# Deeper operand prefetch in the shared projection, and the one-hot selection matrices of the edge aggregation built on ScalarE instead of VectorE

A Trainium2 kernel in raw Bass, reviewed for correctness before it was run.

## The reference

~~~python
import numpy as np
import jax
import jax.numpy as jnp
def _softmax(x, axis=-1):
    return jax.nn.softmax(x, axis=axis)
def _gelu(x):
    return jax.nn.gelu(x, approximate=True)
def _silu(x):
    return jax.nn.silu(x)
def _sigmoid(x):
    return jax.nn.sigmoid(x)
def _layernorm(x, axis=-1, eps=1e-05):
    m = jnp.mean(x, axis=axis, keepdims=True)
    v = jnp.var(x, axis=axis, keepdims=True)
    return (x - m) / jnp.sqrt(v + eps)
def _scatter_add(tgt, idx, src, axis=0):
    return tgt.at[idx].add(src)
def _segment_sum(src, seg, n):
    return jax.ops.segment_sum(src, seg, n)
kernel_name = 'mk_gnn_ffn_d2_gnn_r16_4626be'
def setup_inputs(seed: int=0):
    np.random.seed(seed)
    _w = jnp.asarray
    def _rec_inputs():
        import jax
        import jax.numpy as jnp
        _gk = jax.random.key(seed)
        x = -0.0003713 + 1 * jax.random.normal(jax.random.fold_in(_gk, 1), (3125, 256), jnp.float32)
        _s = jax.random.randint(jax.random.fold_in(_gk, 2), (25000,), 0, 3125, jnp.int32)
        _d = jax.random.randint(jax.random.fold_in(_gk, 3), (25000,), 0, 3125, jnp.int32)
        _loop = jnp.arange(3125, dtype=jnp.int32)
        src = jnp.concatenate([_s, _d, _loop])
        dst = jnp.concatenate([_d, _s, _loop])
        _o = jnp.argsort(dst, stable=True)
        src = src[_o]
        dst = dst[_o]
        return (x, src, dst)
    x, src, dst = _rec_inputs()
    def _L0_gnn_setup():
        import jax, jax.numpy as jnp
        import numpy as np
        N, E, D_IN, D_OUT = (3125, 100000, 256, 256)
        key = jax.random.key(seed)
        k1, k2, k3, k4, k5, k6 = jax.random.split(key, 6)
        x = jax.random.normal(k1, (N, D_IN), dtype=jnp.float32)
        edge_index = jax.random.randint(k2, (2, E), 0, N, dtype=jnp.int64)
        s = 1.0 / np.sqrt(D_IN)
        W1 = jax.random.uniform(k3, (D_OUT, D_IN), minval=-s, maxval=s, dtype=jnp.float32)
        b1 = jax.random.uniform(k4, (D_OUT,), minval=-s, maxval=s, dtype=jnp.float32)
        W2 = jax.random.uniform(k5, (D_OUT, D_IN), minval=-s, maxval=s, dtype=jnp.float32)
        b2 = jax.random.uniform(k6, (D_OUT,), minval=-s, maxval=s, dtype=jnp.float32)
        return {'x': x, 'W1': W1, 'b1': b1, 'W2': W2, 'b2': b2, 'edge_index': edge_index}
    _L0_gnn_all = _L0_gnn_setup()
    _L0_gnn_in = {k: v for k, v in _L0_gnn_all.items() if k in ('W1', 'b1', 'W2', 'b2')}
    del _L0_gnn_all
    def _L0_ffn_setup():
        import jax, jax.numpy as jnp
        import numpy as np
        TOP_K = 2
        LN_EPS = 1e-05
        key = jax.random.key(seed)
        ks = jax.random.split(key, 8)
        B, S, D, E, H = (16, 1024, 256, 8, 1024)
        x = jax.random.normal(ks[0], (B, S, D), dtype=jnp.float32)
        Wr = jax.random.normal(ks[1], (D, E), dtype=jnp.float32) * 0.1
        br = jnp.zeros((E,), dtype=jnp.float32)
        ln_g = jnp.ones((E, D), dtype=jnp.float32)
        ln_b = jnp.zeros((E, D), dtype=jnp.float32)
        W1 = jax.random.normal(ks[2], (E, D, H), dtype=jnp.float32) * (1.0 / np.sqrt(D))
        b1 = jnp.zeros((E, H), dtype=jnp.float32)
        W2 = jax.random.normal(ks[3], (E, H, D), dtype=jnp.float32) * (1.0 / np.sqrt(H))
        b2 = jnp.zeros((E, D), dtype=jnp.float32)
        return {'x': x, 'Wr': Wr, 'br': br, 'ln_g': ln_g, 'ln_b': ln_b, 'W1': W1, 'b1': b1, 'W2': W2, 'b2': b2}
    _L0_ffn_all = _L0_ffn_setup()
    _L0_ffn_in = {k: v for k, v in _L0_ffn_all.items() if k in ('Wr', 'br', 'ln_g', 'ln_b', 'W1', 'b1', 'W2', 'b2')}
    del _L0_ffn_all
    def _L1_gnn_setup():
        import jax, jax.numpy as jnp
        import numpy as np
        N_NODES = 3125
        N_EDGES = 50000
        IN_F = 256
        HEADS = 8
        D = 32
        ALPHA_SLOPE = 0.2
        EPS = 1e-16
        key = jax.random.key(seed)
        k1, k2, k3, k4, k5 = jax.random.split(key, 5)
        x = jax.random.normal(k1, (N_NODES, IN_F), dtype=jnp.float32)
        W = jax.random.normal(k2, (HEADS, IN_F, D), dtype=jnp.float32) * 0.05
        a = jax.random.normal(k3, (HEADS, 5 * D), dtype=jnp.float32) * 0.05
        src = jax.random.randint(k4, (N_EDGES,), 0, N_NODES, dtype=jnp.int32)
        dst = jax.random.randint(k5, (N_EDGES,), 0, N_NODES, dtype=jnp.int32)
        return {'x': x, 'W': W, 'a': a, 'src': src, 'dst': dst}
    _L1_gnn_all = _L1_gnn_setup()
    _L1_gnn_in = {k: v for k, v in _L1_gnn_all.items() if k in ('W', 'a')}
    del _L1_gnn_all
    def _L1_ffn_setup():
        import jax, jax.numpy as jnp
        import numpy as np
        B, S, H, F, E, K = (8, 256, 256, 512, 16, 2)
        EPS = 1e-05
        key = jax.random.key(seed)
        ks = jax.random.split(key, 9)
        sc = 0.02
        return {'x': jax.random.normal(ks[0], (B, S, H), dtype=jnp.float32), 'gate_w': jax.random.normal(ks[1], (H, E), dtype=jnp.float32) * sc, 'gate_b': jnp.zeros((E,), dtype=jnp.float32), 'w1': jax.random.normal(ks[2], (E, H, F), dtype=jnp.float32) * sc, 'b1': jnp.zeros((E, F), dtype=jnp.float32), 'w2': jax.random.normal(ks[3], (E, F, H), dtype=jnp.float32) * sc, 'b2': jnp.zeros((E, H), dtype=jnp.float32), 'gamma': jnp.ones((H,), dtype=jnp.float32), 'beta': jnp.zeros((H,), dtype=jnp.float32)}
    _L1_ffn_all = _L1_ffn_setup()
    _L1_ffn_in = {k: v for k, v in _L1_ffn_all.items() if k in ('gate_w', 'gate_b', 'w1', 'b1', 'w2', 'b2', 'gamma', 'beta')}
    del _L1_ffn_all
    return {'x': x, 'src': src, 'dst': dst, 'L0_gnn_W1': _L0_gnn_in['W1'], 'L0_gnn_b1': _L0_gnn_in['b1'], 'L0_gnn_W2': _L0_gnn_in['W2'], 'L0_gnn_b2': _L0_gnn_in['b2'], 'L0_ffn_Wr': _L0_ffn_in['Wr'], 'L0_ffn_br': _L0_ffn_in['br'], 'L0_ffn_ln_g': _L0_ffn_in['ln_g'], 'L0_ffn_ln_b': _L0_ffn_in['ln_b'], 'L0_ffn_W1': _L0_ffn_in['W1'], 'L0_ffn_b1': _L0_ffn_in['b1'], 'L0_ffn_W2': _L0_ffn_in['W2'], 'L0_ffn_b2': _L0_ffn_in['b2'], 'L1_gnn_W': _L1_gnn_in['W'], 'L1_gnn_a': _L1_gnn_in['a'], 'L1_ffn_gate_w': _L1_ffn_in['gate_w'], 'L1_ffn_gate_b': _L1_ffn_in['gate_b'], 'L1_ffn_w1': _L1_ffn_in['w1'], 'L1_ffn_b1': _L1_ffn_in['b1'], 'L1_ffn_w2': _L1_ffn_in['w2'], 'L1_ffn_b2': _L1_ffn_in['b2'], 'L1_ffn_gamma': _L1_ffn_in['gamma'], 'L1_ffn_beta': _L1_ffn_in['beta']}
def reference(x, src, dst, L0_gnn_W1, L0_gnn_b1, L0_gnn_W2, L0_gnn_b2, L0_ffn_Wr, L0_ffn_br, L0_ffn_ln_g, L0_ffn_ln_b, L0_ffn_W1, L0_ffn_b1, L0_ffn_W2, L0_ffn_b2, L1_gnn_W, L1_gnn_a, L1_ffn_gate_w, L1_ffn_gate_b, L1_ffn_w1, L1_ffn_b1, L1_ffn_w2, L1_ffn_b2, L1_ffn_gamma, L1_ffn_beta):
    import jax
    import jax.numpy as jnp
    def _L0_gnn_ref(x, W1, b1, W2, b2, edge_index):
        import jax, jax.numpy as jnp
        import numpy as np
        N, E, D_IN, D_OUT = (3125, 100000, 256, 256)
        dst = edge_index[0]
        nbr = edge_index[1]
        n = x.shape[0]
        agg = jax.ops.segment_sum(x[nbr], dst, num_segments=n)
        cnt = jax.ops.segment_sum(jnp.ones((nbr.shape[0],), x.dtype), dst, num_segments=n)
        mean = agg / jnp.maximum(cnt, 1.0)[:, None]
        return x @ W1.T + b1 + mean @ W2.T + b2
    def _L0_ffn_ref(x, Wr, br, ln_g, ln_b, W1, b1, W2, b2):
        import jax, jax.numpy as jnp
        import numpy as np
        TOP_K = 2
        LN_EPS = 1e-05
        B, S, D = x.shape
        N = B * S
        xt = x.reshape(N, D)
        logits = xt @ Wr + br
        probs = jax.nn.softmax(logits, axis=-1)
        top_p, top_idx = jax.lax.top_k(probs, TOP_K)
        weights = top_p / top_p.sum(axis=-1, keepdims=True)
        mu = xt.mean(axis=-1, keepdims=True)
        var = ((xt - mu) ** 2).mean(axis=-1, keepdims=True)
        xn = (xt - mu) * jax.lax.rsqrt(var + LN_EPS)
        xe = xn[None, :, :] * ln_g[:, None, :] + ln_b[:, None, :]
        h = jax.nn.gelu(jnp.einsum('end,edh->enh', xe, W1) + b1[:, None, :], approximate=False)
        y = jnp.einsum('enh,ehd->end', h, W2) + b2[:, None, :]
        y_tok = jnp.transpose(y, (1, 0, 2))
        sel = jnp.take_along_axis(y_tok, top_idx[:, :, None], axis=1)
        out = (weights[:, :, None] * sel).sum(axis=1)
        return out.reshape(B, S, D)
    def _L1_gnn_ref(x, W, a, src, dst):
        import jax, jax.numpy as jnp
        import numpy as np
        N_NODES = 3125
        N_EDGES = 50000
        IN_F = 256
        HEADS = 8
        D = 32
        ALPHA_SLOPE = 0.2
        EPS = 1e-16
        n = x.shape[0]
        h = jnp.einsum('ni,hio->nho', x, W)
        hs = h[src]
        hd = h[dst]
        diff = hd - hs
        a1, a2, a3, a4, a5 = jnp.split(a, 5, axis=1)
        lin = jnp.einsum('ehd,hd->eh', hs, a1) + jnp.einsum('ehd,hd->eh', hd, a2) + jnp.einsum('ehd,hd->eh', diff, a3) + jnp.einsum('ehd,hd->eh', jnp.abs(diff), a4) + jnp.einsum('ehd,hd->eh', hs * hd, a5)
        alpha = jnp.where(lin > 0, lin, ALPHA_SLOPE * lin)
        mx = jax.ops.segment_max(alpha, src, num_segments=n)
        e = jnp.exp(alpha - mx[src])
        s = jax.ops.segment_sum(e, src, num_segments=n)
        att = e / (s[src] + EPS)
        out = jax.ops.segment_sum(att[..., None] * hd, src, num_segments=n)
        return out.reshape(n, HEADS * D)
    def _L1_ffn_ref(x, gate_w, gate_b, w1, b1, w2, b2, gamma, beta):
        import jax, jax.numpy as jnp
        import numpy as np
        B, S, H, F, E, K = (8, 256, 256, 512, 16, 2)
        EPS = 1e-05
        gate_logits = x @ gate_w + gate_b
        topk_vals, topk_idx = jax.lax.top_k(gate_logits, K)
        topk_w = jax.nn.softmax(topk_vals, axis=-1)
        h = jax.nn.relu(jnp.einsum('bsh,ehf->bsef', x, w1) + b1)
        expert_out = jnp.einsum('bsef,efh->bseh', h, w2) + b2
        sel = jnp.take_along_axis(expert_out, topk_idx[:, :, :, None], axis=2)
        moe = jnp.sum(topk_w[..., None] * sel, axis=2)
        y = x + moe
        mu = jnp.mean(y, axis=-1, keepdims=True)
        var = jnp.var(y, axis=-1, keepdims=True)
        return (y - mu) / jnp.sqrt(var + EPS) * gamma + beta
    edge_index = jnp.stack([src, dst])
    x = x + _L0_gnn_ref(_layernorm(x, axis=-1), L0_gnn_W1, L0_gnn_b1, L0_gnn_W2, L0_gnn_b2, edge_index)
    x = x + _L0_ffn_ref(_layernorm(x, axis=-1)[None], L0_ffn_Wr, L0_ffn_br, L0_ffn_ln_g, L0_ffn_ln_b, L0_ffn_W1, L0_ffn_b1, L0_ffn_W2, L0_ffn_b2)[0]
    x = x + _L1_gnn_ref(_layernorm(x, axis=-1), L1_gnn_W, L1_gnn_a, src, dst)
    x = x + _L1_ffn_ref(_layernorm(x, axis=-1)[None], L1_ffn_gate_w, L1_ffn_gate_b, L1_ffn_w1, L1_ffn_b1, L1_ffn_w2, L1_ffn_b2, L1_ffn_gamma, L1_ffn_beta)[0]
    return x
_drawn_inputs = setup_inputs
def setup_inputs(seed=0):
    import zlib
    import numpy as np
    out = dict(_drawn_inputs(seed))
    spreads = {'L0_ffn_br': (0.0, 0.1),
     'L0_ffn_ln_g': (1.0, 0.2),
     'L0_ffn_ln_b': (0.0, 0.1),
     'L0_ffn_b1': (0.0, 0.1),
     'L0_ffn_b2': (0.0, 0.1),
     'L1_ffn_gate_b': (0.0, 0.296),
     'L1_ffn_b1': (0.0, 0.8),
     'L1_ffn_b2': (0.0, 0.1),
     'L1_ffn_gamma': (1.0, 0.2),
     'L1_ffn_beta': (0.0, 0.1)}
    factors = {}
    for name, (base, spread) in spreads.items():
        noise = np.random.default_rng([zlib.crc32(name.encode()), seed]).standard_normal(out[name].shape)
        drawn = base * np.exp(spread * noise) if base else spread * noise
        out[name] = jnp.asarray(drawn.astype(out[name].dtype))
    for name, factor in factors.items():
        out[name] = (out[name] * factor).astype(out[name].dtype)
    return out
~~~

## The kernel before

This version passed the check below.

Parts that the change does not touch are left out, as marked.

~~~python
import concourse.bass as bass
from concourse import mybir
from contextlib import ExitStack
F32 = mybir.dt.float32
BF16 = mybir.dt.bfloat16
FP16 = mybir.dt.float16
I32 = mybir.dt.int32
ALU = mybir.AluOpType
ACT = mybir.ActivationFunctionType
AX = mybir.AxisListType.X
P = 128
N, D, E = 3125, 256, 53125
KD = D // P
NT = -(-N // P)
TAIL = N - (NT - 1) * P
NR = NT * P
BINS = NT + 1
EC = -(-E // P)
Q = (E + NT * (P - 1)) // P
HALF = 10
SLOTS = 2 * HALF
PAIRS = SLOTS // 2
Q = -(-Q // SLOTS) * SLOTS
QP = -(-Q // 16) * 16
NOWHERE = QP * P
MID = N // 2
HEADS, HD = 8, 32
HPART = HD // KD
HROW = D + HEADS
DEPTH = 4
PIECE = 13
NP = EC // PIECE
NEG = -1.0e38
SLOPE = 0.2
ROWG = EC // 4
TOP = 2
FEW = 4
LAYERS = (dict(name="L0", experts=8, hidden=1024), dict(name="L1", experts=16, hidden=512))
for layer in LAYERS:
    layer["blocks"] = (TOP * N + layer["experts"] * (P - 1)) // P
class Names:
# ... lines 42 to 54 left out
    def sb(self, name, shape, dt=F32):
        return self.ctx.enter_context(self.nc.sbuf_tensor(f"{self.stage}_{name}", shape, dt))
    def ps(self, name, dt=F32):
        return self.ctx.enter_context(self.nc.psum_tensor(f"{self.stage}_{name}", [P, 512], dt))
    def gather_sem(self, name):
        return Names.whole.enter_context(self.nc.semaphore(f"{self.stage}_{name}"))
    def sem(self, name):
        self.sems.append(self.ctx.enter_context(self.nc.semaphore(f"{self.stage}_{name}")))
# ... lines 63 to 72 left out
class Norm:
    GROUP = 5
    MINE = 3
    def __init__(self, m, tag):
# ... lines 77 to 86 left out
        self.scaled = m.sem(f"{tag}_scaled")
    def over_tiles(self, eng, first, last, step):
        with eng.Fori(0, NT // self.GROUP) as i:
            for j in range(first, last):
# ... lines 91 to 94 left out
    def moments(self, nc, ve):
# ... lines 96 to 107 left out
        ve.drain()
        nc.vector.scalar_tensor_tensor(self.shift[:, :], self.mean[:, :], -1.0, self.scale[:, :], ALU.mult, ALU.mult).then_inc(self.scaled, 1)
    def vector(self, nc, ve, x, z, done):
        self.over_tiles(ve, 0, self.GROUP, lambda t: self.count(nc, x, t))
# ... lines 112 to 128 left out
def constants(nc, c):
    with Names(nc, "const") as m:
# ... lines 131 to 134 left out
        with nc.Block() as block:
            @block.gpsimd
            def _(pool):
# ... lines 138 to 141 left out
                nc.gpsimd.memset(c["upto"][:, :], 1.0).then_inc(made, 1)
                nc.gpsimd.memset(c["ones"][:, :], 1.0).then_inc(made, 1)
                pool.wait_ge(made, 6)
                nc.gpsimd.affine_select(out=c["ident"][:, :], in_=c["ident"][:, :], compare_op=ALU.not_equal, fill=1.0,
# ... lines 146 to 160 left out
            def _(ve):
# ... lines 162 to 167 left out
                nc.vector.tensor_copy(c["before_b"][:, :], c["before"][:, :])
                nc.vector.tensor_copy(c["ones_b"][:, :], c["ones"][:, :]).then_inc(copied, 1)
                ve.wait_ge(copied, 1)
def sort_edges(nc, c, e, src, dst, low_d, slot_d):
    with Names(nc, "sort") as m:
# ... lines 173 to 231 left out
        with nc.Block() as block:
# ... lines 233 to 269 left out
            def _(act):
# ... lines 271 to 286 left out
                with act.Fori(0, EC // 4) as i:
                    for s in range(4):
# ... lines 289 to 292 left out
                        if s % 2 == 0:
                            nc.scalar.activation(src_hot[:, s, :], lane_of[:, s, :], ACT.Copy, scale=low1_f[:, bass.ds(k, 1)])
                        nc.scalar.activation(dst_hot[:, s, :], lane_of[:, s, :], ACT.Copy, scale=dst_f[:, bass.ds(k, 1)]).then_inc(scaled, 1)
            @block.tensor
            def _(pe):
# ... lines 298 to 314 left out
                total = prior_v[:, EC, :]
                nc.tensor.matmul(ps_x[:, 0:BINS], c["ones"][:, :], total, start=True, stop=True)
                nc.tensor.matmul(ps_x[:, BINS:2 * BINS], c["before"][:, :], total, start=True, stop=True)
                nc.tensor.matmul(ps_x[0:BINS, 2 * BINS:2 * BINS + 1], total, c["ones"][:, 0:1], start=True, stop=True).then_inc(sums_done, 1)
                pe.wait_ge(tcol_ready, 1)
                nc.tensor.matmul(ps[3][0:BINS, 0:1], c["upto"][0:BINS, 0:BINS], tcol_f[:, :], start=True, stop=True).then_inc(tcum_done, 1)
                pe.wait_ge(past_ready, 1)
                nc.tensor.matmul(ps[2][:, 0:QP], c["ones"][0:NT, :], past[0:NT, :], start=True, stop=True).then_inc(tile_done, 1)
                pe.sem_inc(looked, DEPTH)
                with pe.Fori(0, NP // DEPTH) as i:
# ... lines 325 to 352 left out
                for g in range(-(-QP // P)):
                    n = min(P, QP - g * P)
                    last = nc.tensor.transpose(ps_x[0:n, g * P:(g + 1) * P], e["slot_src"][:, g * P:g * P + n], c["ident"][:, :])
                last.then_inc(slots_turned, 1)
            @block.vector
            def _(ve):
# ... lines 359 to 379 left out
                ve.drain()
                nc.vector.tensor_tensor(in_tile[:, :, :], tile_col[:, :].unsqueeze(2).to_broadcast([P, EC, BINS]),
                                        c["count_b"][:, 0:BINS].unsqueeze(1).to_broadcast([P, EC, BINS]), ALU.is_equal)
                ve.drain()
                with ve.Fori(0, NP // 2) as i:
                    for s in range(2):
                        ve.wait_ge(counted, 2 * i + s + 1)
                        nc.vector.tensor_tensor(same[:, s, :].rearrange("p (c e) -> p c e", e=P),
                                                low_col[:, bass.ds((2 * i + s) * PIECE, PIECE)].unsqueeze(2).to_broadcast([P, PIECE, P]),
                                                c["count_b"][:, :].unsqueeze(1).to_broadcast([P, PIECE, P]), ALU.is_equal).then_inc(hot_ready, 1)
                ve.wait_ge(kept, 2 + NP)
                with ve.Fori(0, BINS) as t:
# ... lines 392 to 412 left out
                ve.drain()
                nc.vector.tensor_tensor(prior_v[:, 0:EC, :], prior_v[:, 0:EC, :], start[:, :].unsqueeze(1).to_broadcast([P, EC, BINS]),
                                        ALU.add).then_inc(first_ready, 1)
                ve.wait_ge(tcum_done, 1)
# ... lines 417 to 422 left out
                def compare(piece, s):
                    nc.vector.tensor_scalar(lane_hot[:, s, :], low_b[:, s, :], c["lane_f"][:, 0:1], None, ALU.is_equal).then_inc(lane_ready, 1)
                    nc.vector.tensor_tensor(same[:, s, :].rearrange("p (c e) -> p c e", e=P),
                                            low_b[:, s, :].rearrange("p (c e) -> p c e", e=P),
                                            low_col[:, bass.ds(piece * PIECE, PIECE)].unsqueeze(2).to_broadcast([P, PIECE, P]),
                                            ALU.is_equal).then_inc(same_ready, 1)
                def split(piece, s):
                    ve.wait_ge(high_ready, piece + 1)
                    ve.sem_inc(tick, 1)
                    nc.vector.tensor_tensor(rest[:, s, :], prior_v[:, bass.ds(piece * PIECE, PIECE), :].rearrange("p c t -> p (c t)"),
                                            high[:, s, :], ALU.subtract).then_inc(rest_ready, 1)
                def pick(piece, s):
                    ve.wait_ge(looked, DEPTH + piece + 1)
                    ve.sem_inc(tick, 1)
# ... lines 437 to 448 left out
                for s in range(DEPTH):
                    if s >= lag:
                        pick(s - lag, s - lag)
                    look(s, s, 16)
                with ve.Fori(1, NP // DEPTH) as i:
                    for s in range(DEPTH):
                        pick(DEPTH * i + s - lag, (s - lag) % DEPTH)
                        look(DEPTH * i + s, s, 16 * i + 16)
                for n in range(NP - lag, NP):
                    pick(n, n % DEPTH)
                ve.drain()
                nc.vector.tensor_copy(pos_i[:, :], pos[:, :])
# ... lines 461 to 467 left out
                with ve.Fori(0, EC // 4) as i:
                    for s in range(4):
                        k = 4 * i + s
                        ve.wait_ge(placed, 4 * i + s + 1)
                        nc.vector.tensor_scalar(chunk_hot[:, s, :], c["count_h"][:, :], pos_q[:, bass.ds(k, 1)], None, ALU.is_equal)
                        if s % 2:
                            nc.vector.tensor_scalar(src_hot[:, s, :], c["count_h"][:, 0:P], pos_r[:, bass.ds(k, 1)], low1_f[:, bass.ds(k, 1)], ALU.is_equal, ALU.mult)
                        nc.vector.tensor_scalar(lane_of[:, s, :], c["count_h"][:, 0:P], pos_r[:, bass.ds(k, 1)], None, ALU.is_equal).then_inc(place_ready, 1)
                ve.wait_ge(all_placed, 1)
                nc.vector.tensor_scalar(e["slot_src"][:, :], ps_src[:, 0:QP], -1.0, None, ALU.add).then_inc(slots_ready, 1)
                nc.vector.tensor_scalar(e["slot_dst"][:, :], ps_dst[:, 0:QP], float(MID), None, ALU.add)
                ve.wait_ge(slots_turned, 1)
# ... lines 480 to 482 left out
                last.then_inc(rows_kept, 1)
                nc.vector.scalar_tensor_tensor(e["slot_node"][:, :], tile_f[:, :], float(P), e["slot_src"][:, :], ALU.mult, ALU.add).then_inc(end, 1)
                ve.wait_ge(end, 1)
class Project:
    def __init__(self, m, chunks, width):
# ... lines 488 to 495 left out
        self.tick = m.sem("project_tick")
    def over_tiles(self, eng, step, tiles=NT):
        with eng.Fori(0, tiles // 2) as i:
            for s in range(2):
                step(2 * i + s, s)
        for t in range(tiles // 2 * 2, tiles):
            step(t, t % 2)
    def tensor(self, nc, pe, ident, weight):
        pe.sem_inc(self.product, 2)
        pe.sem_inc(self.turn_done, 2)
# ... lines 506 to 512 left out
        def multiply(t, s):
# ... lines 514 to 516 left out
            for j in range(self.chunks):
                last = nc.tensor.matmul(self.out_ps[s][:, 0:self.width], self.turned[:, s, j * P:(j + 1) * P], weight(j),
                                        start=(j == 0), stop=(j == self.chunks - 1))
            last.then_inc(self.product, 1)
        def step(t, s):
            turn(t + 1, 1 - s)
            multiply(t, s)
        turn(0, 0)
        self.over_tiles(pe, step, NT - 1)
        multiply(NT - 1, (NT - 1) % 2)
    def scalar(self, nc, act, keep=None):
        act.sem_inc(self.copied, 2)
        def copy(t, s):
            act.wait_ge(self.turn_done, 2 + t + 1)
            act.wait_ge(self.product, t + 1)
            act.sem_inc(self.tick, 1)
            nc.scalar.activation(self.turned[:, s, :], self.turned_ps[s][:, 0:self.chunks * P], ACT.Copy).then_inc(self.copied, 1)
        def store(t, s):
            act.wait_ge(self.product, 2 + t + 1)
            act.sem_inc(self.tick, 1)
            nc.scalar.activation(keep(t), self.out_ps[s][:, 0:self.width], ACT.Copy).then_inc(self.used, 1)
        if keep is None:
            self.over_tiles(act, copy)
            return
        act.sem_inc(self.used, 2)
        def step(t, s):
            copy(t + 1, 1 - s)
            store(t, s)
        copy(0, 0)
        self.over_tiles(act, step, NT - 1)
        store(NT - 1, (NT - 1) % 2)
    def vector(self, ve, bring, use=None):
        def fetch(t, s):
            ve.wait_ge(self.turn_done, t + 1)
            ve.sem_inc(self.tick, 1)
            bring(t, self.staged[:, s, :]).then_inc(self.brought, 1)
        if use is None:
            self.over_tiles(ve, fetch)
            return
        ve.sem_inc(self.used, 2)
        def finish(t, s):
            ve.wait_ge(self.product, 2 + t + 1)
            ve.sem_inc(self.tick, 1)
            use(t, self.out_ps[s][:, 0:self.width]).then_inc(self.used, 1)
        def step(t, s):
            fetch(t + 1, 1 - s)
            finish(t, s)
        fetch(0, 0)
        self.over_tiles(ve, step, NT - 1)
        finish(NT - 1, (NT - 1) % 2)
def first_norm(nc, x_in, x, z_d):
    with Names(nc, "norm0") as m:
        z = m.sb("z", [P, NT, D])
        norm = Norm(m, "ln")
        cleared, loaded, normed, stored = m.sem("cleared"), m.sem("loaded"), m.sem("normed"), m.sem("stored")
        with nc.Block() as block:
            @block.sync
            def _(sp):
                sp.wait_ge(cleared, 1)
                load_nodes(sp, x, x_in, loaded)
                sp.wait_ge(normed, 2)
                sp.dma_start(rows(z_d, 0, NT), z[:, :, :]).then_inc(stored, 16)
                sp.wait_ge(stored, 16)
            @block.vector
            def _(ve):
                nc.vector.memset(x[:, NT - 1, :], 0.0).then_inc(cleared, 1)
                ve.wait_ge(loaded, 32)
                norm.vector(nc, ve, x, z, normed)
                ve.wait_ge(stored, 16)
            @block.scalar
            def _(act):
                norm.scalar(nc, act, x, z, normed)
class Gather:
    def __init__(self, m, width):
        self.rows = m.sb("rows", [P, SLOTS, width])
        self.index = m.sb("index", [P, SLOTS], I32)
        self.index_ready = m.sem("index_ready")
        self.landed = [m.gather_sem(f"landed{p}") for p in range(PAIRS)]
        self.freed = m.sem("freed")
        self.tick = m.sem("gather_tick")
    def pool(self, nc, pool, e, table):
        with pool.Fori(0, Q // SLOTS) as i:
            for h in range(2):
                pool.wait_ge(self.freed, 2 * i + h + 1)
                pool.sem_inc(self.tick, 1)
                nc.gpsimd.tensor_copy(self.index[:, h * HALF:(h + 1) * HALF],
                                      e["slot_dst"][:, bass.ds(SLOTS * i + h * HALF, HALF)]).then_inc(self.index_ready, 1)
                pool.wait_ge(self.index_ready, 2 * i + h + 1)
                pool.sem_inc(self.tick, 1)
                for s in range(h * HALF, (h + 1) * HALF):
                    pool.indirect_dma_start(out=self.rows[:, s, :], out_offset=None, in_=table[:, :],
                                            in_offset=bass.IndirectOffsetOnAxis(ap=self.index[:, s:s + 1], axis=0)).then_inc(self.landed[s // 2], 16)
def tiles_of(nc, engine, e, first):
    return nc.values_load_multi_w_load_instructions(e["tile_i"][0:1, bass.ds(first, HALF)], engines=[engine], min_val=0, max_val=NT - 1)[1]
def aggregate(nc, stage, c, e, table, width, acc, weight=None):
    out_width = HROW if weight is not None else D
    banks = HALF // 2
    turns = Q // SLOTS
    lead = 2
    with Names(nc, stage) as m:
        g = Gather(m, width)
        pick = m.sb("pick", [P, 2, HALF, P])
        scaled = m.sb("scaled", [P, SLOTS, HROW]) if weight is not None else None
        ps = [m.ps(f"ps{i}") for i in range(banks)]
        pick_ready, scaled_ready, summed, added, weighed, tick = (
            m.sem(n) for n in ("pick_ready", "scaled_ready", "summed", "added", "weighed", "tick"))
        with nc.Block() as block:
            @block.gpsimd
            def _(pool):
                g.pool(nc, pool, e, table)
            @block.scalar
            def _(act):
                if weight is None:
                    return
                with act.Fori(0, turns) as i:
                    for h in range(2):
                        act.wait_ge(g.freed, 2 * i + h + 1)
                        act.sem_inc(tick, 1)
                        nc.scalar.activation(scaled[:, h * HALF:(h + 1) * HALF, D:HROW],
                                             weight[:, bass.ds((2 * i + h) * HALF * HEADS, HALF * HEADS)].rearrange("p (s h) -> p s h", h=HEADS),
                                             ACT.Copy).then_inc(weighed, 1)
            @block.tensor
            def _(pe):
                pe.sem_inc(g.freed, 2)
                with pe.Fori(0, turns) as i:
                    for s in range(SLOTS):
                        k, h = SLOTS * i + s, s // HALF
                        if s % HALF == 0:
                            pe.wait_ge(pick_ready, 2 * i + h + 1)
                            if weight is not None:
                                pe.wait_ge(weighed, 2 * i + h + 1)
                        if s % 2 == 0 and weight is None:
                            pe.wait_ge(g.landed[s // 2], 32 * i + 32)
                        elif s % 2 == 0:
                            pe.wait_ge(scaled_ready, PAIRS * i + s // 2 + 1)
                        pe.wait_ge(added, k + 1)
                        pe.sem_inc(tick, 1)
                        rhs = g.rows[:, s, 0:D] if weight is None else scaled[:, s, :]
                        last = nc.tensor.matmul(ps[s % banks][:, 0:out_width], pick[:, h, s % HALF, :], rhs, start=True, stop=True)
                        last.then_inc(summed, 1)
                        if s % HALF == HALF - 1:
                            pe.wait_ge(summed, k + 1)
                            pe.sem_inc(g.freed, 1)
            @block.vector
            def _(ve):
                def choose(half, h):
                    nc.vector.tensor_tensor(pick[:, h, :, :], c["count_f"][:, 0:P].unsqueeze(1).to_broadcast([P, HALF, P]),
                                            e["slot_src"][:, bass.ds(half * HALF, HALF)].unsqueeze(2).to_broadcast([P, HALF, P]),
                                            ALU.is_equal).then_inc(pick_ready, 1)
                def scale(pair, p, turn):
                    if weight is None:
                        return
                    ve.wait_ge(g.landed[p], turn)
                    ve.sem_inc(tick, 1)
                    nc.vector.tensor_tensor(scaled[:, 2 * p:2 * p + 2, 0:D].rearrange("p s (h d) -> p s h d", d=HD),
                                            g.rows[:, 2 * p:2 * p + 2, 0:D].rearrange("p s (h d) -> p s h d", d=HD),
                                            weight[:, bass.ds(pair * 2 * HEADS, 2 * HEADS)].rearrange("p (s h) -> p s h", h=HEADS).unsqueeze(3).to_broadcast([P, 2, HEADS, HD]),
                                            ALU.mult).then_inc(scaled_ready, 1)
                def add(k, s, tile):
                    mine = acc[:, bass.ds(tile * HROW, out_width)]
                    ve.wait_ge(summed, k + 1)
                    ve.wait_ge(added, banks + k)
                    ve.sem_inc(tick, 1)
                    nc.vector.tensor_tensor(mine, mine, ps[s % banks][:, 0:out_width], ALU.add).then_inc(added, 1)
                def half(i, h, last):
                    tiles = tiles_of(nc, nc.vector.engine, e, SLOTS * i + h * HALF)
                    if not (last and h):
                        ve.wait_ge(g.freed, 2 * i + h + 1)
                        ve.sem_inc(tick, 1)
                        choose(2 * i + h + 1, 1 - h)
                    for p in range(h * HALF // 2, (h + 1) * HALF // 2):
                        ahead = p + lead
                        if not (last and ahead >= PAIRS):
                            scale(PAIRS * i + ahead, ahead % PAIRS, 32 * i + 32 * (1 + ahead // PAIRS))
                        for s in (2 * p, 2 * p + 1):
                            add(SLOTS * i + s, s, tiles[s % HALF])
                nc.vector.memset(acc[:, :], 0.0).then_inc(added, 1)
                choose(0, 0)
                for p in range(lead):
                    scale(p, p, 32)
                ve.sem_inc(added, banks - 1)
                with ve.Fori(0, turns - 1) as i:
                    for h in range(2):
                        half(i, h, False)
                for h in range(2):
                    half(turns - 1, h, True)
def mean_layer(nc, c, e, a, x, z_d, acc):
    with Names(nc, "mean") as m:
        z = m.sb("z", [P, NT, D])
        w = m.sb("w", [P, 2 * KD, D])
        bias = m.sb("bias", [P, 2, D])
        per = m.sb("per", [P, NT])
        project = Project(m, 2 * KD, D)
        loaded, z_in, end = m.sem("loaded"), m.sem("z_in"), m.sem("end")
        with nc.Block() as block:
            @block.sync
            def _(sp):
                sp.dma_start(z[:, :, :], rows(z_d, 0, NT)).then_inc(z_in, 16)
                for j, name in enumerate(("L0_gnn_W1", "L0_gnn_W2")):
                    sp.dma_start(w[:, j * KD:(j + 1) * KD, :], a[name].rearrange("(k p) o -> p k o", p=P)).then_inc(loaded, 16)
                for j, name in enumerate(("L0_gnn_b1", "L0_gnn_b2")):
                    sp.dma_start(bias[:, j, :], a[name].partition_broadcast(P)).then_inc(loaded, 16)
            @block.vector
            def _(ve):
                nc.vector.tensor_scalar(per[:, :], e["degree"][:, :], 1.0, None, ALU.max)
                ve.drain()
                nc.vector.reciprocal(per[:, :], per[:, :])
                ve.wait_ge(loaded, 64)
                nc.vector.tensor_tensor(bias[:, 0, :], bias[:, 0, :], bias[:, 1, :], ALU.add)
                ve.drain()
                nc.vector.tensor_tensor(x[:, :, :], x[:, :, :], bias[:, 0, :].unsqueeze(1).to_broadcast([P, NT, D]), ALU.add)
                ve.drain()
                def use(t, out):
                    mine = x[:, bass.ds(t, 1), :].rearrange("p t d -> p (t d)")
                    return nc.vector.tensor_tensor(mine, mine, out, ALU.add)
                def bring(t, place):
                    nc.vector.tensor_copy(place[:, 0:D], tile_of(z, t))
                    return nc.vector.tensor_scalar(place[:, D:2 * D], acc[:, bass.ds(t * HROW, D)], per[:, bass.ds(t, 1)], None, ALU.mult)
                ve.wait_ge(z_in, 16)
                ve.sem_inc(end, 1)
                project.vector(ve, bring, use)
                ve.drain().then_inc(end, 1)
            @block.scalar
# ... lines 740 to 745 left out
def route(nc, layer, c, a, x, r, w, gate, gate_bias, z_d, xs_d, again):
    EX, NB, H, tag = layer["experts"], layer["blocks"], layer["hidden"], layer["name"]
    low = f"{tag}_ffn_W" if tag == "L0" else f"{tag}_ffn_w"
    with Names(nc, f"route{tag}") as m:
# ... lines 750 to 778 left out
        loaded, normed, var_again, rooted_again, cleared, zeroed = (m.sem(n) for n in ("loaded", "normed", "var_again", "rooted_again", "cleared", "zeroed"))
        tables, hot_ready, summed, spread, away, pos_ready = m.sem("tables"), m.sem("hot_ready"), m.sem("summed"), m.sem("spread"), m.sem("away"), m.sem("pos_ready")
        place_ready, sent = m.sem("place_ready"), [m.gather_sem(f"sent{s}") for s in range(FEW)]
        kept, tick = m.sem("kept"), m.sem("tick")
        z_done = 1 if z_d is not None else 0
        with nc.Block() as block:
            @block.sync
            def _(sp):
# ... lines 787 to 789 left out
                with sp.Fori(0, NB) as b:
                    sp.dma_start(xs_d[bass.ds(b * P, P), :], blank).then_inc(zeroed, 16)
                if z_d is not None:
                    sp.wait_ge(normed, 2)
                    sp.dma_start(rows(z_d, 0, NT), z[:, :, :]).then_inc(kept, 16)
                    sp.wait_ge(kept, 16)
            @block.scalar
            def _(act):
# ... lines 798 to 807 left out
                act.wait_ge(spread, 1)
                nc.scalar.activation(r["weight"][:, 1, :], first[:, :], ACT.Exp).then_inc(away, 1)
            @block.tensor
            def _(pe):
# ... lines 812 to 814 left out
                for k in range(TOP):
                    chosen = hot[:, k, :, :].rearrange("p t e -> p (t e)")
                    nc.tensor.matmul(before_ps[k][:, 0:NT * EX], c["before_b"][:, :], chosen, start=True, stop=True)
                    last = nc.tensor.matmul(total_ps[k][:, 0:NT * EX], c["ones_b"][:, :], chosen, start=True, stop=True)
                last.then_inc(summed, 1)
            @block.vector
            def _(ve):
# ... lines 822 to 824 left out
                if again:
                    nc.vector.tensor_tensor(again_scale[:, :], norm.raw[:, :], norm.scale[:, :], ALU.mult)
                    ve.drain()
                    nc.vector.tensor_tensor(again_scale[:, :], again_scale[:, :], norm.scale[:, :], ALU.mult)
                    ve.drain()
                    nc.vector.tensor_scalar(again_scale[:, :], again_scale[:, :], 1e-5, None, ALU.add).then_inc(var_again, 1)
                def use(t, out):
                    return nc.vector.tensor_tensor(logits[:, bass.ds(t, 1), :].rearrange("p t e -> p (t e)"), out, gate_b[:, :], ALU.add)
                ve.wait_ge(normed, 2)
                ve.sem_inc(tick, 1)
                project.vector(ve, lambda t, place: nc.vector.tensor_copy(place, tile_of(z, t)), use)
                ve.wait_ge(tables, 2)
                nc.vector.tensor_scalar(rank[:, :], c["count_f"][:, 0:EX], -1.0, float(EX), ALU.mult, ALU.add)
                ve.drain()
                for k in range(TOP):
# ... lines 840 to 842 left out
                    ve.drain()
                    nc.vector.tensor_tensor(taken[:, :, :], logits[:, :, :], best[:, k, :].unsqueeze(2).to_broadcast(shape), ALU.is_equal)
                    ve.drain()
                    nc.vector.tensor_tensor(taken[:, :, :], taken[:, :, :], rank[:, :].unsqueeze(1).to_broadcast(shape), ALU.mult)
                    ve.drain()
                    nc.vector.tensor_reduce(first[:, :], taken[:, :, :], AX, ALU.max)
                    ve.drain()
                    nc.vector.tensor_tensor(mine, rank[:, :].unsqueeze(1).to_broadcast(shape), first[:, :].unsqueeze(2).to_broadcast(shape), ALU.is_equal)
                    ve.drain()
                    nc.vector.scalar_tensor_tensor(logits[:, :, :], mine, NEG, logits[:, :, :], ALU.mult, ALU.add)
                    ve.drain()
                    nc.vector.tensor_tensor(mine, mine, valid[:, :].unsqueeze(2).to_broadcast(shape), ALU.mult)
                    ve.drain()
                nc.vector.tensor_tensor(first[:, :], best[:, 1, :], best[:, 0, :], ALU.subtract).then_inc(spread, 1)
                nc.vector.memset(column[:, 0, :], 0.0).then_inc(hot_ready, 1)
                ve.wait_ge(away, 1)
                nc.vector.tensor_scalar(first[:, :], r["weight"][:, 1, :], 1.0, None, ALU.add)
                ve.drain()
                nc.vector.reciprocal(r["weight"][:, 0, :], first[:, :])
                ve.drain()
                nc.vector.tensor_tensor(r["weight"][:, 1, :], r["weight"][:, 1, :], r["weight"][:, 0, :], ALU.mult)
                ve.wait_ge(summed, 1)
                for k in range(TOP):
                    nc.vector.tensor_copy(before[:, k, :, :].rearrange("p t e -> p (t e)"), before_ps[k][:, 0:NT * EX])
# ... lines 867 to 884 left out
                for ex in range(EX):
                    nc.vector.scalar_tensor_tensor(owner_f[:, :], c["count_f"][0:1, 0:NB], ends[0:1, ex:ex + 1], owner_f[:, :], ALU.is_ge, ALU.add)
                    ve.drain()
                nc.vector.tensor_scalar(base[:, :], base[:, :], float(P), None, ALU.mult)
# ... lines 889 to 893 left out
                ve.drain()
                nc.vector.tensor_tensor(prior, prior, base[:, :].unsqueeze(1).to_broadcast(flat), ALU.add)
                ve.drain()
                nc.vector.tensor_tensor(prior, prior, hot[:, :, :, :].rearrange("p k t e -> p (k t) e"), ALU.mult)
# ... lines 898 to 946 left out
def experts(nc, layer, c, a, r, w, xs_d, ys_d):
    EX, NB, H, tag = layer["experts"], layer["blocks"], layer["hidden"], layer["name"]
    HC = H // P
# ... lines 950 to 952 left out
    with Names(nc, f"experts{tag}") as m:
# ... lines 954 to 972 left out
        with nc.Block() as block:
# ... lines 974 to 996 left out
            def _(pe):
# ... lines 998 to 1004 left out
                def hide(b, s):
# ... lines 1006 to 1009 left out
                    for hc in range(HC):
# ... lines 1011 to 1014 left out
                        if hc % 4 == 3:
                            last.then_inc(hidden, 1)
                def finish(b, s):
                    ex = pe.value_load(r["owner"][0:1, bass.ds(b, 1)], min_val=0, max_val=EX - 1)
                    pe.wait_ge(acted, (2 + b + 1) * banks)
# ... lines 1020 to 1058 left out
            def _(ve):
                def scale(b, s, lagging):
                    ve.wait_ge(turned, 2 + b + 1)
                    if lagging:
# ... lines 1063 to 1096 left out
def combine(nc, layer, r, ys_d, target, after):
    tag = layer["name"]
    with Names(nc, f"combine{tag}") as m:
# ... lines 1100 to 1104 left out
        with nc.Block() as block:
            @block.gpsimd
            def _(pool):
                def fetch(t, s, n):
                    pool.wait_ge(used, t + 1)
                    pool.sem_inc(tick, 1)
# ... lines 1111 to 1121 left out
            def _(ve):
# ... lines 1123 to 1125 left out
                def add(t, s, n, turn):
# ... lines 1127 to 1129 left out
                    for k in range(TOP):
                        nc.vector.scalar_tensor_tensor(mine, ys[0:n, s, k, :], r["weight"][0:n, k, bass.ds(t, 1)], mine, ALU.mult, ALU.add).then_inc(used if k == TOP - 1 else first, 1)
                        if k < TOP - 1:
                            ve.wait_ge(first, t + 1)
# ... lines 1134 to 1148 left out
class Finish:
    GROUP = 5
# ... lines 1151 to 1190 left out
def heads(nc, c, a, x, split, h_d, coef):
    G = 5
# ... lines 1193 to 1285 left out
def scores(nc, c, e, split, h_d, slot_d, coef, score):
    turns = Q // SLOTS
    HP = HALF // 2
    PARTS = 3
    W = PARTS * HEADS
    JOINED = (0, 2, 3, 4)
    with Names(nc, "scores") as m:
# ... lines 1293 to 1307 left out
        with nc.Block() as block:
# ... lines 1309 to 1318 left out
            def _(pe):
# ... lines 1320 to 1335 left out
                def reduce(i, p):
                    if p % HP == 0:
                        pe.wait_ge(g.freed, 2 * i + p // HP + 1)
                    pe.wait_ge(joined, HP + PAIRS * i + p + 1)
                    pe.sem_inc(tick, 1)
# ... lines 1341 to 1378 left out
            def _(ve):
                def keep(half, f):
                    ve.wait_ge(reduced, PAIRS + half * HP + HP)
                    ve.sem_inc(tick, 1)
                    nc.vector.tensor_reduce(total[:, :, :], sum_ps[f][:, 0:HALF * W].rearrange("p (s k h) -> p s h k", h=HEADS, k=PARTS), AX, ALU.add).then_inc(summed, 1)
                    ve.wait_ge(summed, half + 1)
                    ve.sem_inc(tick, 1)
                    nc.vector.tensor_tensor(score[:, bass.ds(half * (HALF * HEADS), HALF * HEADS)].rearrange("p (s h) -> p s h", h=HEADS),
                                            total[:, :, :], g.rows[:, f * HALF:(f + 1) * HALF, D:HROW], ALU.add).then_inc(g.freed, 1)
                def choose(i, f):
                    ve.wait_ge(lanes_in[f], 16 * i + 16)
                    ve.wait_ge(g.freed, 2 * i + f + 1)
                    ve.sem_inc(tick, 1)
                    nc.vector.tensor_scalar(minus[:, f, :], lanes[:, f, :], c["lane_f"][:, 0:1], -1.0, ALU.is_equal, ALU.mult).then_inc(minus_ready, 1)
                def stage(i, p, tiles):
                    ve.wait_ge(reduced, PAIRS * i + p + 1)
# ... lines 1395 to 1404 left out
                def join(i, p):
# ... lines 1406 to 1408 left out
                    nc.vector.tensor_tensor(joint[:, p % HP, :, :], size[:, p % HP, :, 0, :], size[:, p % HP, :, 1, :], ALU.add).then_inc(joined, 1)
                def half(i, f, first=False, last=False):
                    more = not (last and f)
                    nxt, other = i + f, 1 - f
# ... lines 1413 to 1443 left out
def edge_softmax(nc, c, e, score):
    W = QP * HEADS
    BLK = W // P
    with Names(nc, "softmax") as m:
# ... lines 1448 to 1463 left out
        G = BLK // 4
        with nc.Block() as block:
# ... lines 1466 to 1500 left out
            def _(ve):
# ... lines 1502 to 1510 left out
                nc.vector.tensor_tensor(score[:, :], score[:, :], slope[:, :], ALU.max).then_inc(lin, 1)
                nc.vector.tensor_copy(node_h[:, :].rearrange("p (q h) -> p q h", h=HEADS), e["slot_node"][:, :].unsqueeze(2).to_broadcast([P, QP, HEADS])).then_inc(named, 1)
                for j, lane in enumerate((0, P - 1)):
                    nc.vector.tensor_copy(picks[:, j, :], c["ident"][:, lane:lane + 1].to_broadcast([P, P]))
# ... lines 1515 to 1615 left out
def build(nc, a, out):
    with Names.whole, Names(nc, "all") as keep:
        def dram(name, shape, dt=F32):
            return nc.dram_tensor(name, shape, dt, kind="Internal").ap()
# ... lines 1620 to 1649 left out
def kernel(**inputs):
# ... lines 1651 to 1663 left out
    for name, v in laid.items():
        v = np.ascontiguousarray(v)
        arrays[f"in_{name}"] = v
        args[name] = nc.dram_tensor(f"in_{name}", v.shape, mybir.dt.from_np(v.dtype), kind="ExternalInput").ap()
    out = nc.dram_tensor("out_x", (N, D), F32, kind="ExternalOutput").ap()
# ... lines 1669 to 1671 left out
~~~

## The change

The change takes work off VectorE's critical path in the two aggregation stages. The 0/1 selection matrix `pick` is now made by ScalarE as `relu(1 - |slot_src - lane|)`, which equals the old `is_equal` for integer lanes. VectorE is left with scaling and adding. In `Project.vector` the staging copy now runs two tiles ahead, so TensorE's next transpose does not wait behind the consumer of the current product.

~~~diff
--- before.py
+++ after.py
@@ -558,13 +558,15 @@
             ve.wait_ge(self.product, 2 + t + 1)
             ve.sem_inc(self.tick, 1)
             use(t, self.out_ps[s][:, 0:self.width]).then_inc(self.used, 1)
         def step(t, s):
-            fetch(t + 1, 1 - s)
+            fetch(t + 2, s)
             finish(t, s)
-        fetch(0, 0)
-        self.over_tiles(ve, step, NT - 1)
-        finish(NT - 1, (NT - 1) % 2)
+        for t in range(2):
+            fetch(t, t)
+        self.over_tiles(ve, step, NT - 2)
+        for t in range(NT - 2, NT):
+            finish(t, t % 2)
 def first_norm(nc, x_in, x, z_d):
     with Names(nc, "norm0") as m:
         z = m.sb("z", [P, NT, D])
         norm = Norm(m, "ln")
@@ -617,22 +619,29 @@
         g = Gather(m, width)
         pick = m.sb("pick", [P, 2, HALF, P])
         scaled = m.sb("scaled", [P, SLOTS, HROW]) if weight is not None else None
         ps = [m.ps(f"ps{i}") for i in range(banks)]
-        pick_ready, scaled_ready, summed, added, weighed, tick = (
-            m.sem(n) for n in ("pick_ready", "scaled_ready", "summed", "added", "weighed", "tick"))
+        apart, pick_ready, scaled_ready, summed, added, weighed, tick = (
+            m.sem(n) for n in ("apart", "pick_ready", "scaled_ready", "summed", "added", "weighed", "tick"))
         with nc.Block() as block:
             @block.gpsimd
             def _(pool):
                 g.pool(nc, pool, e, table)
             @block.scalar
             def _(act):
-                if weight is None:
-                    return
                 with act.Fori(0, turns) as i:
                     for h in range(2):
                         act.wait_ge(g.freed, 2 * i + h + 1)
                         act.sem_inc(tick, 1)
+                        for s in range(HALF):
+                            last = nc.scalar.activation(pick[:, h, s, :], c["count_f"][:, 0:P], ACT.Abs, scale=-1.0,
+                                                        bias=e["slot_src"][:, bass.ds((2 * i + h) * HALF + s, 1)])
+                        last.then_inc(apart, 1)
+                        act.wait_ge(apart, 2 * i + h + 1)
+                        act.sem_inc(tick, 1)
+                        nc.scalar.activation(pick[:, h, :, :], pick[:, h, :, :], ACT.Relu, scale=-1.0, bias=c["ones"][:, 0:1]).then_inc(pick_ready, 1)
+                        if weight is None:
+                            continue
                         nc.scalar.activation(scaled[:, h * HALF:(h + 1) * HALF, D:HROW],
                                              weight[:, bass.ds((2 * i + h) * HALF * HEADS, HALF * HEADS)].rearrange("p (s h) -> p s h", h=HEADS),
                                              ACT.Copy).then_inc(weighed, 1)
             @block.tensor
@@ -658,12 +667,8 @@
                             pe.wait_ge(summed, k + 1)
                             pe.sem_inc(g.freed, 1)
             @block.vector
             def _(ve):
-                def choose(half, h):
-                    nc.vector.tensor_tensor(pick[:, h, :, :], c["count_f"][:, 0:P].unsqueeze(1).to_broadcast([P, HALF, P]),
-                                            e["slot_src"][:, bass.ds(half * HALF, HALF)].unsqueeze(2).to_broadcast([P, HALF, P]),
-                                            ALU.is_equal).then_inc(pick_ready, 1)
                 def scale(pair, p, turn):
                     if weight is None:
                         return
                     ve.wait_ge(g.landed[p], turn)
@@ -679,20 +684,15 @@
                     ve.sem_inc(tick, 1)
                     nc.vector.tensor_tensor(mine, mine, ps[s % banks][:, 0:out_width], ALU.add).then_inc(added, 1)
                 def half(i, h, last):
                     tiles = tiles_of(nc, nc.vector.engine, e, SLOTS * i + h * HALF)
-                    if not (last and h):
-                        ve.wait_ge(g.freed, 2 * i + h + 1)
-                        ve.sem_inc(tick, 1)
-                        choose(2 * i + h + 1, 1 - h)
                     for p in range(h * HALF // 2, (h + 1) * HALF // 2):
                         ahead = p + lead
                         if not (last and ahead >= PAIRS):
                             scale(PAIRS * i + ahead, ahead % PAIRS, 32 * i + 32 * (1 + ahead // PAIRS))
                         for s in (2 * p, 2 * p + 1):
                             add(SLOTS * i + s, s, tiles[s % HALF])
                 nc.vector.memset(acc[:, :], 0.0).then_inc(added, 1)
-                choose(0, 0)
                 for p in range(lead):
                     scale(p, p, 32)
                 ve.sem_inc(added, banks - 1)
                 with ve.Fori(0, turns - 1) as i:
~~~

## The check

The check is the build for the chip, then a run in the instruction-level simulator with its race detector on. The run must end, and the outputs must be finite and agree with the reference within bounds. The ways it can end:

A. it passes
B. a data race: two accesses to the same memory (SBUF, PSUM or DRAM) that nothing orders, a PSUM bank conflict among them
C. a semaphore race: a wait that different increments can meet, or an increment or clear that is not ordered with a wait and can change what the wait sees
D. deadlock or hang: instructions wait on each other for ever, whether the build finds the cycle, the simulator stops, or the run times out
E. NaN or inf turns up in an output or on the way
F. wrong values: finite, but they differ from the reference by more than the check allows
G. a read of memory that was never written or still holds another tile's data, or an access out of bounds
H. the build refuses the kernel: no space, an operand or instruction that the hardware rules do not allow, or a check of the builder such as low-precision accumulation
I. the chip stops the program with an error

## The review, before the run

**Project.vector.** NT is 25.
- Prologue fetches tiles 0 and 1. `over_tiles(ve, step, 23)` runs t = 0..21 in the loop and t = 22 after it, fetching 2..24. The tail finishes 23 and 24. That is 25 fetches and 25 finishes.
- `fetch(t + 2, s)` keeps the parity of `staged[:, s, :]`. Its wait becomes `turn_done >= t + 3`; with the initial 2 this means transpose t has read that half.
- No cycle: TensorE issues turn(t) before multiply(t-1), and VectorE has already finished t-1 when it fetches t+2.

**Values of `pick`.** `slot_src` holds integers 0..127, or -1 in an empty slot. Abs gives |slot_src - j|, exact in fp32. Relu with scale -1 and bias 1 gives 1 at equality and 0 elsewhere; -1 gives 0 for every j. The column `(2 * i + h) * HALF + s` reaches 439, inside QP = 448. Abs and Relu are cheap functions present in every table set, as the Trainium skill (ScalarE: Activation LUTs) states. A per-partition operand with a loop-dependent column is already used as `scale=low1_f[:, bass.ds(k, 1)]`.

**Ordering of `pick`.**
- Half n waits `freed >= n + 1`, so half n-2 has been read by its matmuls.
- Ten Abs writes precede `last.then_inc(apart, 1)`. The wait `apart >= n + 1` orders them before the in-place Relu.
- Relu raises `pick_ready`, 44 times in all, against TensorE's 44 waits. No deadlock: halves 0 and 1 need only the initial 2 in `freed`.

**`scaled` after VectorE lost its `freed` wait.** Scaling pair 10i+p+2 overwrites slots last read at k <= 20i+2p-15. VectorE has already waited on `summed` through 20i+2p. Safe. Columns D:HROW belong to ScalarE and are still guarded by `freed`.

**`added`, the least trusted place.** VectorE starts with `nc.vector.memset(acc[:, :], 0.0).then_inc(added, 1)` and later runs `ve.sem_inc(added, banks - 1)`, which adds 4. The first increment fires when the memset completes; the second is a bare sequencer increment. The Trainium skill (PSUM — Partial Sum Buffer) says a sequencer instruction waits only for dispatch of earlier engine work. The kernel relies on that distinction too: TensorE waits on `summed` before its own `sem_inc(g.freed, 1)`. So +1 and +4 have no fixed order.

TensorE's first wait is `pe.wait_ge(added, k + 1)` with k = 0, a threshold of 1, which either increment meets alone.

Before the change, `choose(0, 0)` stood behind the memset on VectorE and raised `pick_ready`. TensorE waited for that first, so the memset's increment was always in the count before the wait on `added`.

Now `pick_ready` comes from ScalarE, which depends only on TensorE's `freed`.
- With a weight, `scaled_ready` still comes from VectorE behind the memset, so the order survives.
- With `weight is None`, TensorE waits only on ScalarE and on `landed[0]`. Nothing orders the memset's +1 before the wait.
- The memset covers 25 * 264 = 6600 elements, about 7 µs at one per cycle, so the +4 may well arrive first.

Thresholds 2, 3 and 4 need the +4, and 5 needs both; only threshold 1 is ambiguous. The arithmetic survives either way, because `add` waits for `banks + k`, at least 5, before touching `acc`. The likely fault is therefore a report about the semaphore, not bad data. It escapes if the detector treats one engine's increments as ordered by program.

**Space and bounds.** One extra semaphore per aggregate stage, no new buffer, PSUM unchanged. Gathered rows and their indices are untouched.

Chances: A 0.38, B 0.04, C 0.47, D 0.03, E 0.01, F 0.02, G 0.01, H 0.03, I 0.01.

Forecast: C

## The result

The version failed with a semaphore race.

~~~text
SemaphoreRace: PE (I-1950) waits for semaphore $166 sum0_added >= 1, which can be met by DVE (I-2067) (incremented it to 1) and also by DVE (I-2068) (incremented it to 5): on hardware the wait may pass after either.
~~~

## The repair

A later version passed the same check. Against the failing version:

~~~diff
--- before.py
+++ after.py
@@ -685,22 +685,23 @@
                     nc.vector.tensor_tensor(mine, mine, ps[s % banks][:, 0:out_width], ALU.add).then_inc(added, 1)
                 def half(i, h, last):
                     tiles = tiles_of(nc, nc.vector.engine, e, SLOTS * i + h * HALF)
                     for p in range(h * HALF // 2, (h + 1) * HALF // 2):
                         ahead = p + lead
                         if not (last and ahead >= PAIRS):
                             scale(PAIRS * i + ahead, ahead % PAIRS, 32 * i + 32 * (1 + ahead // PAIRS))
                         for s in (2 * p, 2 * p + 1):
                             add(SLOTS * i + s, s, tiles[s % HALF])
-                nc.vector.memset(acc[:, :], 0.0).then_inc(added, 1)
+                nc.vector.memset(acc[:, :], 0.0)
+                ve.drain()
                 for p in range(lead):
                     scale(p, p, 32)
-                ve.sem_inc(added, banks - 1)
+                ve.sem_inc(added, banks)
                 with ve.Fori(0, turns - 1) as i:
                     for h in range(2):
                         half(i, h, False)
                 for h in range(2):
                     half(turns - 1, h, True)
 def mean_layer(nc, c, e, a, x, z_d, acc):
     with Names(nc, "mean") as m:
         z = m.sb("z", [P, NT, D])
         w = m.sb("w", [P, 2 * KD, D])
~~~

## Why

The race is over `added` at the start of `aggregate`. VectorE raised it in two ways before any tile was added:

- `nc.vector.memset(acc[:, :], 0.0).then_inc(added, 1)` adds 1 when the memset completes.
- `ve.sem_inc(added, banks - 1)` adds 4, since `banks` is `HALF // 2` = 5.

TensorE's wait is `pe.wait_ge(added, k + 1)`. On the first trip at s = 0, k is 0 and the threshold is 1. The +1 alone meets it, and so does the +4 alone. The message says this: the wait for `>= 1` can be met by the instruction that took the count to 1 and by the one that took it to 5. Thresholds 2 to 4 cannot be met without the +4, and 5 needs both, so only the first wait is ambiguous.

Both VectorE lines were there in the version that passed. What changed is what TensorE waits for beforehand. `choose(0, 0)` stood on VectorE between the memset and the `sem_inc`, and its `is_equal` raised `pick_ready`. TensorE runs `pe.wait_ge(pick_ready, 2 * i + h + 1)` before it looks at `added`. By the time it asked for 1, the memset's increment was therefore already in the count, and the +4 could not be what released it.

The change moved the making of `pick` to ScalarE. Besides its own `apart`, that path waits only on `freed`, which TensorE itself raises by 2 at the start. With `weight is None`, TensorE's other early wait is `g.landed[0]`, raised by the gathers. Nothing from VectorE stands before the wait on `added` any more.

The two instruction numbers in the message, I-2067 and I-2068, are adjacent. That fits an unweighted stage, where `scale` returns at once and emits nothing between memset and `sem_inc`. The call that builds `sum0` is in lines left out.

The repair removes the fault at its root:

- The memset loses its `then_inc`, and `ve.sem_inc(added, banks)` raises the count from 0 to 5 in one step. Every threshold from 1 to 5 now has one possible source, and the total of 5 is as before.
- `ve.drain()` replaces the memset's other duty. The first `add` waits for `banks + k` = 5, which used to prove that the memset had finished. A bare `sem_inc` would not prove that. Now the drain, which stands ahead of that `add` on VectorE itself, vouches for it: the Trainium skill (PSUM — Partial Sum Buffer) describes a drain as waiting for the engine to go fully idle, though it advises putting the increment on the drain itself.

So the repair cures the ambiguity and does not merely silence the check. It touches no other line, so the two-ahead `fetch` in `Project.vector`, the Abs and Relu that build `pick`, and the removed `freed` wait on VectorE all pass as the change wrote them.

The evidence does not settle whether the weighted aggregation would also have been reported. There `scaled_ready` still comes from VectorE behind the memset, which suggests not, but the run stopped at `sum0`. Nor is it shown whether `sem_inc(added, banks)` without the drain would be refused, or for what reason (not run).

## On a chip

Probably only the checker objects. If the +4 arrived first, TensorE would write `ps[0]` to `ps[3]`, whose earlier contents no add in this stage needs, and VectorE's first `add` still needs a count of 5, which includes the memset. This rests on the code; no chip run is shown.

## The review in hindsight

The review forecast C and named the semaphore, the wait, the threshold of 1 and both increments that the message later listed. The deciding step was to ask what the removed `choose(0, 0)` had ordered besides `pick`: "TensorE waited for that first, so the memset's increment was always in the count before the wait on `added`." From there it separated the two stages and found that `weight is None` leaves no VectorE signal ahead of the wait.

It still kept 0.38 for a pass, on the chance that "the detector treats one engine's increments as ordered by program". The run closed that question for this case: the tool did not take the `sem_inc` as ordered behind the memset's completion increment, though both are on VectorE. The kernel's own line `pe.wait_ge(summed, k + 1)` before `pe.sem_inc(g.freed, 1)`, which the review cited, already pointed that way.

Its statement that in the weighted stage the order survives was not tested by itself; the repair changes both stages at once. The other items it closed, `Project.vector`, the values of `pick` and the reuse of `scaled`, stand, since the repaired version keeps those lines and passes.

## What to carry to other kernels

When work moves from one engine to another, list every wait that its old completion increment fed, and ask what else on the old engine that increment stood behind. Here `pick_ready` had also been carrying the news that the memset was done.

A semaphore whose starting credit comes partly from a completing instruction and partly from a bare `sem_inc` has an ambiguous first wait when the two increments have no fixed order, either part alone reaches the threshold and nothing else orders that wait against either increment; the version that passed had such an order in `pick_ready`. Prefer to give the credit in one increment. If that increment must also vouch for earlier work on its engine, check that a wait or an explicit drain covers that work, or put the increment on the instruction that does the work or on the drain itself, in the form of this kernel's `ve.drain().then_inc(end, 1)`.
